# A change to a kernel

A Trainium2 kernel in raw Bass. Each change is traced through the code before it is run; then its result is given, and at the end why.

## The inputs

From the reference program:

~~~python
kernel_name = 'mk_decoder_postln_d1_seqx_r8_c7bbd2'
~~~

The reference program's inputs, by name, type and shape:

~~~text
x: float32 [8, 256, 256]
ctx_2048: float32 [8, 64, 256]
itok_BxS_0_1023: int32 [8, 256]
L0_attn_W_Q: float32 [16, 256, 128]
L0_attn_b_Q: float32 [16, 128]
L0_attn_W_K: float32 [16, 256, 128]
L0_attn_b_K: float32 [16, 128]
L0_attn_W_V: float32 [16, 256, 128]
L0_attn_b_V: float32 [16, 128]
L0_attn_W_O: float32 [16, 128, 256]
L0_attn_b_O: float32 [256]
L0_xattn_W_kvc: float32 [256, 64]
L0_xattn_W_dq: float32 [256, 96]
L0_xattn_W_uq: float32 [96, 2048]
L0_xattn_W_qr: float32 [96, 1024]
L0_xattn_W_uk: float32 [64, 2048]
L0_xattn_W_kr: float32 [64, 64]
L0_xattn_W_uv: float32 [64, 2048]
L0_xattn_W_o: float32 [2048, 256]
L0_ffn_router_w: float32 [8, 256]
L0_ffn_w_gate: float32 [8, 256, 176]
L0_ffn_w_up: float32 [8, 256, 176]
L0_ffn_w_down: float32 [8, 176, 256]
L0_ffn_sw_gate: float32 [256, 704]
L0_ffn_sw_up: float32 [256, 704]
L0_ffn_sw_down: float32 [704, 256]
L0_ffn_shared_gate_w: float32 [256]
~~~

## The kernel

This version passes the check below. Parts that the changes do not touch are left out, as marked.

~~~python
from contextlib import ExitStack
import numpy as np
import concourse.bass as bass
from concourse import mybir
ALU = mybir.AluOpType
ACT = mybir.ActivationFunctionType
F32 = mybir.dt.float32
F32R = mybir.dt.float32r
BF16 = mybir.dt.bfloat16
I32 = mybir.dt.int32
AX_X = mybir.AxisListType.X
P = 128
B, T, D = 8, 256, 256
KC = D // P
TT = T // P
NT = B * TT
H, HD = 16, 128
PAIRS = H // 2
UNITS = 2 * B
KT, KVC, QC, R = 64, 64, 96, 64
LOOKBACK = 8
E, I, SI = 8, 176, 704
GATES = E + 1
CH = -(-(E * I + SI) // P)
LAST = E * I + SI - (CH - 1) * P
GT = 512
GROUPS = B * T // GT
GTT = GT // P
RING = 4
BIG = 1e30
XSCALE = float(1.0 / np.sqrt(HD + R).astype(np.float32))
EPS = 1e-5
NEG = -1e30
def build(nc, t, out):
    ctx = ExitStack()
    with ctx:
        def sb(name, shape, dt=F32, where=ctx):
            return where.enter_context(nc.sbuf_tensor(name, shape, dt))
        def sem(name):
            return ctx.enter_context(nc.semaphore(name))
        bank = [ctx.enter_context(nc.psum_tensor(f"bank{i}", [P, 512], F32)) for i in range(8)]
# ... lines 42 to 45 left out
        ln_stats = sb("ln_stats", [P, NT, 6])
# ... lines 47 to 57 left out
        ctxT = sb("ctxT", [P, KC, B * KT], where=p0)
# ... lines 59 to 64 left out
        xcosK = sb("xcosK", [P, KT], where=p0)
        xsinK = sb("xsinK", [P, KT], where=p0)
        p2 = ExitStack()
        wqrh = sb("wqrh", [QC, PAIRS, 2 * R], F32R, where=p2)
        wqrl = sb("wqrl", [QC, PAIRS, 2 * R], F32R, where=p2)
        kvc = sb("kvc", [P, B * KT], where=p2)
        Mh = sb("Mh", [P, PAIRS, D], F32R, where=p2)
        Ml = sb("Ml", [P, PAIRS, D], F32R, where=p2)
        KPh = sb("KPh", [QC, B, H, KT], F32R, where=p2)
        KPl = sb("KPl", [QC, B, H, KT], F32R, where=p2)
        krT = sb("krT", [P, B, KT], where=p2)
        pen = sb("pen", [P, NT, KT], where=p2)
        RB = sb("RB", [P, 2 * KT], where=p2)
# ... lines 78 to 83 left out
        xrec = sb("xrec", [P, TT, H], where=p2)
        wdqh = sb("wdqh", [P, KC, QC], F32R, where=p2)
        wdql = sb("wdql", [P, KC, QC], F32R, where=p2)
        xcosQ = sb("xcosQ", [P, T], where=p2)
        xsinQ = sb("xsinQ", [P, T], where=p2)
        p2pre = ExitStack()
        wqr = sb("wqr", [QC, PAIRS, 2 * R], where=p2pre)
        AT = sb("AT", [KVC, H, QC], where=p2pre)
        krc = sb("krc", [P, B, KT], where=p2pre)
        pen2 = sb("pen2", [P, NT, KT], where=p2pre)
        p2pre.close()
        p2loop = ExitStack()
        rq = sb("rq", [P, 2, 2, 2, T], where=p2loop)
        qrT = sb("qrT", [P, PAIRS, T], where=p2loop)
        p2loop.close()
        p2.close()
        p1 = ExitStack()
        xraw = sb("xraw", [P, KC, B * T], where=p1)
# ... lines 102 to 121 left out
        V = sb("V", [P, B, TT, 2 * HD], where=p1)
# ... lines 123 to 128 left out
        zl = sb("zl", [P, 2, B, T], F32R, where=p1)
        p1.close()
        p0.close()
        p3 = ExitStack()
        guraw = sb("guraw", [P, RING, 2, KC, P], where=p3)
        dnraw = sb("dnraw", [P, RING, D], where=p3)
        p3x = ExitStack()
        xs = sb("xs", [P, TT, H, KT], where=p3x)
        xpT = sb("xpT", [P, TT, PAIRS, P], where=p3x)
        VO = sb("VO", [P, PAIRS, D], where=p3x)
# ... lines 139 to 167 left out
        p3.close()
        bQK, bS = (bank[0], bank[1]), (bank[2], bank[3])
        bT, bZ, bVO = bank[4], (bank[5], bank[7]), bank[6]
        ln_bank = (bank[5], bank[7])
        A_BANKS, KP_BANKS = (0, 1, 3, 4), (2, 0, 1, 3)
        VO_BANKS, ROT_BANKS, F_BANKS = (5, 6, 7, 0), (1, 3, 4, 5), (0, 6)
        ROTS = PAIRS // 2
        x_in = [sem(f"x_in{i}") for i in range(4)]
        y_in = sem("y_in")
# ... lines 177 to 207 left out
        yadd_done = sem("yadd_done")
        norm_done = sem("norm_done")
        rope_done = sem("rope_done")
        stat_done = sem("stat_done")
# ... lines 212 to 218 left out
        xtl_done = sem("xtl_done")
# ... lines 220 to 223 left out
        wdql_done = sem("wdql_done")
        wqrh_done = sem("wqrh_done")
        wqrl_done = sem("wqrl_done")
        zero_done = sem("zero_done")
        seg_done = sem("seg_done")
        pen_step = sem("pen_step")
        pre_mm = sem("pre_mm")
        pre_cp = sem("pre_cp")
        ml_done = sem("ml_done")
        kp_lo = sem("kp_lo")
        kr_mm = sem("kr_mm")
        kr_mul = sem("kr_mul")
        kr_done = sem("kr_done")
        raw_in = [sem(f"raw_in{i}") for i in range(RING)]
# ... lines 238 to 267 left out
        qcl_done = sem("qcl_done")
        qr_mm = sem("qr_mm")
        rq_done = sem("rq_done")
        swap_cp = sem("swap_cp")
        qr_ready = sem("qr_ready")
        bdh_done = sem("bdh_done")
        bd_ready = sem("bd_ready")
        xs_done = sem("xs_done")
        xmax_done = sem("xmax_done")
# ... lines 277 to 282 left out
        pt_cp = sem("pt_cp")
        f_done = sem("f_done")
        y2_done = sem("y2_done")
        QK, ROT, SC, NORM, TR, PV, ZLO, WO, ADD = 8, 7, 6, 5, 4, 3, 2, 1, 0
        def attention(eng, step):
            for s in range(-QK, 0):
                step(0, 0, s, 0, UNITS)
            with eng.Fori(0, PAIRS - 1) as pair:
                base = pair * UNITS
                for s in range(UNITS):
                    step(base, pair, s, 0, 2 * UNITS)
            for s in range(UNITS):
                step((PAIRS - 1) * UNITS, PAIRS - 1, s, 0, UNITS)
        def where(k):
            return k // UNITS, k % UNITS // B, k % B
        LN_GROUP = 512 // D
        def phase_one_over(eng):
            eng.wait_ge(wo_done, PAIRS * B + 8)
            eng.wait_ge(yadd_done, PAIRS * B + 1)
            eng.wait_ge(rope_done, PAIRS * UNITS)
            eng.wait_ge(zh_done, PAIRS * UNITS)
        def ln_act_std(act, n):
            act.wait_ge(mv_done, NT * (n + 1))
            act.activation(ln_std[:, :], ln_mv[:, :, 1], ACT.Sqrt, bias=eps_t[:, 0:1]).then_inc(std_done, 1)
        def ln_act_hi(act, n):
            for g in range(B):
                act.wait_ge(xt_done, B * n + g + 1)
                act.activation(xh[:, :, g * T:(g + 1) * T], ln_bank[g % 2][:, :], ACT.Copy).then_inc(xth_done, 1)
        def ln_dve_normalise(dve, n):
            dve.wait_ge(std_done, n + 1)
            dve.reciprocal(ln_rstd[:, :], ln_std[:, :]).then_inc(rstd_done, 1)
            dve.wait_ge(rstd_done, n + 1)
            for i in range(NT):
                dve.tensor_scalar(y[:, i, :], y[:, i, :], ln_mv[:, i, 0:1], ln_rstd[:, i:i + 1], ALU.subtract,
                                  ALU.mult).then_inc(xn_done, 1)
        def ln_dve_lo(dve, n):
            for g in range(B):
                dve.wait_ge(xth_done, B * n + g + 1)
                cols = slice(g * T, (g + 1) * T)
                dve.tensor_tensor(xl[:, :, cols], ln_bank[g % 2][:, :], xh[:, :, cols].bitcast(F32),
                                  ALU.subtract).then_inc(xtl_done, 1)
        def ln_pe_transpose(pe, n):
            for g in range(B):
                if g >= 2:
                    pe.wait_ge(xtl_done, B * n + g - 1)
                for i in range(TT):
                    pe.wait_ge(xn_done, NT * n + g * TT + i + 1)
                    for c in range(KC):
                        ins = pe.transpose(ln_bank[g % 2][:, c * T + i * P:c * T + (i + 1) * P],
                                           y[:, g * TT + i, c * P:(c + 1) * P], ident[:, :])
                ins.then_inc(xt_done, 1)
        XW = [(wukT[:, :, :], "wukT"), (wuqT[:, :, :], "wuqT"), (wuvT[:, :, :], "wuvT"), (wox[:, :, :], "wox"),
              (ctxT[:, :, :], "ctxT"), (wkvc[:, :, :], "wkvc"), (wkr[:, :, :], "wkr"), (wdq[:, :, :], "wdq"),
              (seg_i[:, :], "seg"), (keys[:, :], "keys"), (xcosK[:, :], "xcosK"), (xsinK[:, :], "xsinK")]
        def cross(eng, prologue, body):
            prologue()
            with eng.Fori(0, B - 1) as b:
                body(b, True)
            body(B - 1, False)
        R_STEPS = 24
        def phase_two_over(eng):
            eng.wait_ge(f_done, NT)
            eng.wait_ge(y2_done, NT + 2)
            eng.wait_ge(pt_cp, 2 * NT + 2)
        UP = 2
# ... lines 348 to 360 left out
        def rows(c):
            return P if c % CH < CH - 1 else LAST
        def reuse(eng, sem_, base, k):
            if isinstance(base, int) and base + k < 2 and k < CH:
                return
            eng.wait_ge(sem_, base + (k if k % CH == 0 else k - 1))
        block = ctx.enter_context(nc.Block())
        @block.sync
        def _(sp):
# ... lines 370 to 390 left out
                sp.dma_start(oraw[:, :, :], t["wo"][pair + 1]).then_inc(oraw_in, 16)
            phase_one_over(sp)
            sp.dma_start(wqr[:, :, :], t["wqr"]).then_inc(wqr_in, 16)
            sp.dma_start(xcosQ[:, :], t["xcosQ"]).then_inc(table_in, 16)
            sp.dma_start(xsinQ[:, :], t["xsinQ"]).then_inc(table_in, 16)
            sp.wait_ge(qr_ready, 1)
            sp.wait_ge(a_done, 1)
            for c in range(CH):
                if c >= RING:
                    sp.wait_ge(wg_ready, c - RING + 1)
                sp.dma_start(guraw[:, c % RING, :, :, :], t["wgu"][c]).then_inc(raw_in[c % RING], 16)
# ... lines 402 to 412 left out
        def _(pool):
            splits = [0]
            def split(hi, lo, raw, raw_sem, raw_count, number, ready):
                pool.wait_ge(raw_sem, raw_count)
                pool.sem_inc(passed_pool, 1)
                pool.tensor_copy(hi, raw).then_inc(w_hi, 1)
                pool.wait_ge(w_hi, number + 1)
                pool.tensor_tensor(lo, raw, hi.bitcast(F32), ALU.subtract).then_inc(ready, 1)
            def split_qk(hh, pair, number):
                split(wqkh[hh][:, :, :], wqkl[hh][:, :, :], qkraw[hh][:, :, :], qkraw_in[hh],
                      (pair + 1) * 16, number, wqk_ready)
            def split_v(pair, number):
                split(wvh[:, :, :], wvl[:, :, :], vraw[:, :, :], vraw_in, (pair + 1) * 16, number, wv_ready)
# ... lines 426 to 465 left out
            pool.tensor_tensor(wqrl[:, :, :], wqr[:, :, :], wqrh[:, :, :].bitcast(F32), ALU.subtract)\
                .then_inc(wqrl_done, 1)
            pool.wait_ge(seg_done, 1)
            every_key = keys[:, :].unsqueeze(1).broadcast_to([P, NT, KT])
            every_seg = seg[:, :].unsqueeze(2).broadcast_to([P, NT, KT])
            pool.tensor_tensor(pen[:, :, :], every_key, every_seg, ALU.subtract).then_inc(pen_step, 1)
            pool.wait_ge(pen_step, 1)
            pool.tensor_scalar(pen2[:, :, :], pen[:, :, :], 0.0, None, ALU.is_gt).then_inc(pen_step, 1)
            pool.tensor_scalar(pen[:, :, :], pen[:, :, :], float(-LOOKBACK), None, ALU.is_lt).then_inc(pen_step, 1)
            pool.wait_ge(pen_step, 3)
            pool.tensor_tensor(pen[:, :, :], pen[:, :, :], pen2[:, :, :], ALU.add).then_inc(pen_step, 1)
            pool.wait_ge(pen_step, 4)
            pool.tensor_scalar(pen[:, :, :], pen[:, :, :], NEG, None, ALU.mult).then_inc(pen_step, 1)
            pool.wait_ge(kr_mul, 2)
            pool.tensor_tensor(krT[:, :, :], krc[:, :, :], krT[:, :, :], ALU.add).then_inc(kr_done, 1)
            def rotary(b):
                for i in range(ROTS):
                    pool.wait_ge(rq_done, b * ROTS + (i + 1))
                    pool.tensor_tensor(qrT[:, 2 * i:2 * i + 2, :], rq[:, i % 2, 0, :, :], rq[:, i % 2, 1, :, :], ALU.add)\
                        .then_inc(qr_ready, 1)
            def subtract(b, j):
                pool.wait_ge(xmax_done, 2 * b + (j + 1))
                pool.tensor_tensor(xs[:, j, :, :], xs[:, j, :, :], xmax[:, j, :].unsqueeze(2).broadcast_to([P, H, KT]),
                                   ALU.subtract).then_inc(xsub_done, 1)
            def prologue():
                rotary(0)
                subtract(0, 0)
            def body(b, more):
                subtract(b, 1)
                if more:
                    rotary(b + 1)
                    subtract(b + 1, 0)
# ... lines 498 to 516 left out
        def _(act):
# ... lines 518 to 531 left out
            def step(base, pair, s, lo, hi):
# ... lines 533 to 564 left out
                if lo <= k < hi:
# ... lines 566 to 569 left out
                    act.activation(zh[:, hh, b, :], bZ[k % 2][:, 0:T], ACT.Identity,
                                   bias=bv[:, bass.ds((pair + ahead) * 2 + hh, 1)]).then_inc(zh_done, 1)
            attention(act, step)
            phase_one_over(act)
            act.wait_ge(pre_mm, 1)
            act.activation(kvc[:, :], bank[2][:, :], ACT.Copy).then_inc(pre_cp, 1)
            for g in range(4):
                act.wait_ge(pre_mm, g + 2)
                act.activation(AT[:, 4 * g:4 * g + 4, :], bank[A_BANKS[g]][0:KVC, 0:4 * QC], ACT.Copy)\
                    .then_inc(pre_cp, 1)
            ln_act_std(act, 0)
            for g in range(4):
                act.wait_ge(pre_mm, g + 6)
                act.activation(Mh[:, 2 * g:2 * g + 2, :], bank[A_BANKS[g]][:, :], ACT.Copy).then_inc(pre_cp, 1)
            for h in range(H):
                act.wait_ge(pre_mm, h + 10)
                act.activation(KPh[:, :, h, :], bank[KP_BANKS[h % 4]][0:QC, :].rearrange("p (b k) -> p b k", b=B),
                               ACT.Copy).then_inc(pre_cp, 1)
            ln_act_hi(act, 0)
            def latent(b):
                act.wait_ge(a_done, b + 1)
                act.activation(qch[:, :], bank[4][0:QC, 0:T], ACT.Copy).then_inc(qch_done, 1)
            def keys_of(b):
                act.sem_inc(passed_act, 1)
                for i in range(4):
                    r = slice(i * R // 2, (i + 1) * R // 2)
                    act.activation(RB[r, i % 2 * KT:(i % 2 + 1) * KT], krT[r, bass.ds(b, 1), :], ACT.Copy)
                for r in (slice(0, KVC), slice(KVC, P)):
                    ins = act.activation(BDh[r, r], kvc[r, bass.ds(b * KT, KT)], ACT.Copy)
                ins.then_inc(bdh_done, 1)
            def rotary(b, lo, hi):
                for i in range(lo, hi):
                    act.wait_ge(qr_mm, b * ROTS + (i + 1))
                    if not (isinstance(b, int) and b * ROTS + i < 2):
                        act.wait_ge(qr_ready, b * ROTS + (i - 1))
                    src = bank[ROT_BANKS[i]][:, :].rearrange("p (i t) -> p i t", i=2)
                    act.activation(rq[0:R, i % 2, 1, :, :], src[R:P], ACT.Copy)
                    act.activation(rq[R:P, i % 2, 1, :, :], src[0:R], ACT.Copy).then_inc(swap_cp, 1)
            def exp(b, j):
                act.wait_ge(xsub_done, 2 * b + (j + 1))
                act.activation(xs[:, j, :, :], xs[:, j, :, :], ACT.Exp).then_inc(xexp_done, 1)
            def prologue():
                act.wait_ge(pre_cp, 1)
                act.wait_ge(zero_done, 1)
                act.wait_ge(kr_done, 1)
                keys_of(0)
                latent(0)
                rotary(0, 0, ROTS)
                exp(0, 0)
            def weighted(b, lo, hi):
                for e in range(lo, hi):
                    act.wait_ge(vo_mm, 4 * b + (e + 1))
                    act.activation(VO[:, 2 * e:2 * e + 2, :], bank[VO_BANKS[e]][:, :], ACT.Copy).then_inc(vo_cp, 1)
            def transposed(b, j):
                for half in range(2):
                    act.wait_ge(e_done, 4 * b + (2 * j + half + 1))
                    act.activation(xpT[:, j, 4 * half:4 * half + 4, :], bank[6 + half][:, :], ACT.Copy)\
                        .then_inc(pt_cp, 1)
            def body(b, more):
                if more:
                    latent(b + 1)
                weighted(b, 0, 2)
                if more:
                    rotary(b + 1, 0, 2)
                weighted(b, 2, 4)
                exp(b, 1)
                transposed(b, 0)
                if more:
                    rotary(b + 1, 2, ROTS)
                    act.wait_ge(bd_ready, b + 1)
                    keys_of(b + 1)
                transposed(b, 1)
                if more:
                    exp(b + 1, 0)
# ... lines 644 to 661 left out
            def step(base, g, s, lo, hi):
                k = s + UP
                if lo <= k < hi:
                    b, r = k % CH % 2, rows(k)
                    act.wait_ge(g_done, base + (k + 1))
                    reuse(act, gut_done, base, k)
                    act.activation(act_g[0:r, b, :], bank[b][0:r, :], ACT.Silu).then_inc(silu_done, 1)
                    act.wait_ge(hf_done, base + (k + 1))
                    reuse(act, d_done, base, k)
                    act.activation(hh_[0:r, b, :], hf[0:r, b, :], ACT.Copy).then_inc(hh_done, 1)
                if s == 4 and not (isinstance(g, int) and g == 0):
                    std(g - 1)
            def std(g):
                act.wait_ge(mv_done, 2 * NT + g * GTT + GTT)
                act.sem_inc(passed_act, 1)
                cols = bass.ds(g * GTT, GTT)
                act.activation(ln_std[:, cols], ln_mv[:, cols, 1], ACT.Sqrt, bias=eps_t[:, 0:1]).then_inc(std_done, 1)
            def end(g):
                if isinstance(g, int) and g == GROUPS - 1:
                    std(g)
            mlp(act, step, end)
        @block.vector
        def _(dve):
# ... lines 685 to 691 left out
            def step(base, pair, s, lo, hi):
# ... lines 693 to 703 left out
                if lo <= k < hi and where(k)[1] == 1:
                    b = where(k)[2]
                    dve.wait_ge(wo_done, pair * B + (b + 9))
                    if early and b == 0:
                        dve.wait_ge(y_init, NT)
                    dve.wait_ge(yadd_done, pair * B + (b + 1))
                    dve.tensor_tensor(y[:, 2 * b:2 * b + 2, :], bVO[:, :], y[:, 2 * b:2 * b + 2, :],
                                      ALU.add).then_inc(yadd_done, 1)
                k = s + ZLO
                if lo <= k < hi:
                    ahead, hh, b = where(k)
                    dve.wait_ge(zh_done, base + (k + 1))
                    dve.scalar_tensor_tensor(zl[:, hh, b, :], bZ[k % 2][:, 0:T],
                                             bv[:, bass.ds((pair + ahead) * 2 + hh, 1)],
                                             zh[:, hh, b, :].bitcast(F32), ALU.add, ALU.subtract).then_inc(zl_done, 1)
                k = s + SC
                if lo <= k < hi:
# ... lines 721 to 734 left out
                if s == -1:
                    dve.wait_ge(y_in, 16)
                    for i in range(NT):
                        dve.tensor_tensor(y[:, i, :], y[:, i, :], bo[:, :], ALU.add).then_inc(y_init, 1)
                    dve.wait_ge(y_init, NT)
            attention(dve, step)
            dve.wait_ge(yadd_done, PAIRS * B + 1)
            for i in range(NT):
                dve.bn_stats(ln_stats[:, i, :], y[:, i, :]).then_inc(stat_done, 1)
            for i in range(NT):
                dve.wait_ge(stat_done, i + 1)
                dve.bn_aggr(ln_mv[:, i, :], ln_stats[:, i, :]).then_inc(mv_done, 1)
            ln_dve_normalise(dve, 0)
            phase_one_over(dve)
            for g in range(4):
                dve.wait_ge(pre_cp, g + 6)
                dve.tensor_tensor(Ml[:, 2 * g:2 * g + 2, :], bank[A_BANKS[g]][:, :], Mh[:, 2 * g:2 * g + 2, :].bitcast(F32),
                                  ALU.subtract).then_inc(ml_done, 1)
            for j, (dst, table) in enumerate(((krc, xcosK), (krT, xsinK))):
                dve.wait_ge(kr_mm, j + 1)
                dve.tensor_tensor(dst[:, :, :], bank[(5, 7)[j]][:, :].rearrange("p (b k) -> p b k", b=B),
                                  table[:, :].unsqueeze(1).broadcast_to([P, B, KT]), ALU.mult).then_inc(kr_mul, 1)
            for h in range(H):
                dve.wait_ge(pre_cp, h + 10)
                dve.tensor_tensor(KPl[:, :, h, :], bank[KP_BANKS[h % 4]][0:QC, :].rearrange("p (b k) -> p b k", b=B),
                                  KPh[:, :, h, :].bitcast(F32), ALU.subtract).then_inc(kp_lo, 1)
            ln_dve_lo(dve, 0)
            dve.sem_inc(y2_done, 2)
            def latent(b):
                dve.wait_ge(qch_done, b + 1)
                dve.tensor_tensor(qcl[:, :], bank[4][0:QC, 0:T], qch[:, :].bitcast(F32), ALU.subtract).then_inc(qcl_done, 1)
            def rotary(b, lo, hi):
                for i in range(lo, hi):
                    dve.wait_ge(swap_cp, b * ROTS + (i + 1))
                    src = bank[ROT_BANKS[i]][:, :].rearrange("p (i t) -> p i t", i=2)
                    both = lambda table: table[:, :].unsqueeze(1).broadcast_to([P, 2, T])
                    dve.tensor_tensor(rq[:, i % 2, 0, :, :], src, both(xcosQ), ALU.mult)
                    dve.tensor_tensor(rq[:, i % 2, 1, :, :], rq[:, i % 2, 1, :, :], both(xsinQ), ALU.mult)\
                        .then_inc(rq_done, 1)
            def keys_of(b):
                dve.wait_ge(bdh_done, b + 1)
                for r in (slice(0, KVC), slice(KVC, P)):
                    ins = dve.tensor_tensor(BDl[r, r], kvc[r, bass.ds(b * KT, KT)], BDh[r, r].bitcast(F32), ALU.subtract)
                ins.then_inc(bd_ready, 1)
            def softmax_in(b, j):
                n = 2 * b + (j + 1)
                dve.wait_ge(c_done, n)
                for half in range(2):
                    dve.scalar_tensor_tensor(xs[:, j, 8 * half:8 * half + 8, :],
                                             bank[2 * j + half][:, :].rearrange("p (h k) -> p h k", h=8), XSCALE,
                                             pen[:, bass.ds(2 * b + j, 1), :].broadcast_to([P, 8, KT]),
                                             ALU.mult, ALU.add).then_inc(xs_done, 1)
            def maxima(b, j):
                dve.wait_ge(xs_done, 4 * b + (2 * j + 2))
                dve.tensor_reduce(xmax[:, j, :], xs[:, j, :, :], AX_X, ALU.max).then_inc(xmax_done, 1)
            def softmax_out(b, j):
                n = 2 * b + (j + 1)
                dve.wait_ge(xexp_done, n)
                dve.tensor_reduce(xsum[:, j, :], xs[:, j, :, :], AX_X, ALU.add).then_inc(xsum_done, 1)
                dve.wait_ge(xsum_done, n)
                dve.reciprocal(xrec[:, j, :], xsum[:, j, :]).then_inc(xrec_done, 1)
                dve.wait_ge(xrec_done, n)
                dve.tensor_tensor(xs[:, j, :, :], xs[:, j, :, :], xrec[:, j, :].unsqueeze(2).broadcast_to([P, H, KT]),
                                  ALU.mult).then_inc(xp_ready, 1)
            def add(b, j):
                dve.wait_ge(f_done, 2 * b + (j + 1))
                rows = y[:, bass.ds(2 * b + j, 1), :]
                dve.tensor_tensor(rows, bank[F_BANKS[j]][:, 0:D], rows, ALU.add).then_inc(y2_done, 1)
            def stats(b):
                for j in range(TT):
                    dve.wait_ge(y2_done, 2 * b + (j + 3))
                    dve.sem_inc(passed_dve, 1)
                    dve.bn_stats(ln_stats[:, j, :], y[:, bass.ds(2 * b + j, 1), :]).then_inc(stat_done, 1)
                dve.wait_ge(stat_done, NT + 2 * b + 2)
                dve.sem_inc(passed_dve, 1)
                for j in range(TT):
                    ins = dve.bn_aggr(mv_tile[:, j, :], ln_stats[:, j, :])
                ins.then_inc(aggr_done, 1)
                dve.wait_ge(aggr_done, b + 1)
                dve.tensor_copy(ln_mv[:, bass.ds(2 * b, 2), :], mv_tile[:, 0:2, :]).then_inc(mv_done, 2)
            def prologue():
                dve.wait_ge(table_in, 32)
                dve.wait_ge(zero_done, 1)
                keys_of(0)
                latent(0)
                rotary(0, 0, ROTS)
                dve.wait_ge(pen_step, 5)
                softmax_in(0, 0)
                maxima(0, 0)
            def body(b, more):
                softmax_in(b, 1)
                if more:
                    latent(b + 1)
                maxima(b, 1)
                softmax_out(b, 0)
                if more:
                    rotary(b + 1, 0, 2)
                softmax_out(b, 1)
                if more:
                    rotary(b + 1, 2, ROTS)
                    keys_of(b + 1)
                add(b, 0)
                if more:
                    softmax_in(b + 1, 0)
                    maxima(b + 1, 0)
                add(b, 1)
                stats(b)
# ... lines 842 to 845 left out
            def then(ins):
                count[0] += 1
                ins.then_inc(r_step, 1)
                dve.wait_ge(r_step, count[0])
# ... lines 850 to 897 left out
            def normalise(g):
                dve.wait_ge(std_done, g + 3)
                dve.reciprocal(ln_rstd[:, bass.ds(g * GTT, GTT)], ln_std[:, bass.ds(g * GTT, GTT)]).then_inc(rstd_done, 1)
                dve.wait_ge(rstd_done, g + 3)
                for i in range(GTT):
                    rows_ = y[:, bass.ds(g * GTT + i, 1), :]
                    dve.tensor_scalar(rows_, rows_, ln_mv[:, bass.ds(g * GTT + i, 1), 0],
                                      ln_rstd[:, bass.ds(g * GTT + i, 1)], ALU.subtract, ALU.mult).then_inc(xn_done, 1)
# ... lines 906 to 925 left out
        def _(pe):
# ... lines 927 to 929 left out
            def three_pass(dst, lh, ll, rh, rl, first, last):
                pe.matmul(dst, lh, rh, start=first, stop=False)
                pe.matmul(dst, ll, rh, start=False, stop=False)
                return pe.matmul(dst, lh, rl, start=False, stop=last)
# ... lines 934 to 1017 left out
            for g in range(4):
                for h in range(4 * g, 4 * g + 4):
                    ins = pe.matmul(bank[A_BANKS[g]][0:KVC, h % 4 * QC:(h % 4 + 1) * QC], wukT[:, h, :], wuqT[:, h, :],
                                    start=True, stop=True)
                ins.then_inc(pre_mm, 1)
            pe.wait_ge(pre_cp, 1)
            for j in range(2):
                pe.matmul(bank[(5, 7)[j]][:, :], wkr[:, j, :], kvc[0:KVC, :], start=True, stop=True).then_inc(kr_mm, 1)
            for g in range(4):
                pe.wait_ge(pre_cp, g + 2)
                for h in range(4 * g, 4 * g + 4):
                    ins = pe.matmul(bank[A_BANKS[g]][h % 2 * 64:h % 2 * 64 + 64, h // 2 % 2 * D:(h // 2 % 2 + 1) * D],
                                    wuvT[:, h, :], wox[:, h, :], start=True, stop=True)
                ins.then_inc(pre_mm, 1)
            for h in range(H):
                pe.wait_ge(pre_cp, 9 if h < 4 else h + 6)
                if h < 4:
                    pe.wait_ge(ml_done, 4)
                else:
                    pe.wait_ge(kp_lo, h - 3)
                pe.matmul(bank[KP_BANKS[h % 4]][0:QC, :], AT[:, h, :], kvc[0:KVC, :], start=True, stop=True)\
                    .then_inc(pre_mm, 1)
            pe.wait_ge(kp_lo, H)
            pe.wait_ge(kr_mul, 2)
            ln_pe_transpose(pe, 0)
            pe.wait_ge(pre_cp, 9 + H)
            pe.wait_ge(wdql_done, 1)
            pe.wait_ge(wqrl_done, 1)
            pe.wait_ge(xtl_done, B)
            pe.sem_inc(pt_cp, 2)
            def latent(b):
                for c in range(KC):
                    ins = three_pass(bank[4][0:QC, 0:T], wdqh[:, c, :], wdql[:, c, :], xh[:, c, bass.ds(b * T, T)],
                                     xl[:, c, bass.ds(b * T, T)], c == 0, c == KC - 1)
                ins.then_inc(a_done, 1)
            def rotary(b, lo, hi):
                for i in range(lo, hi):
                    for j in range(2):
                        ins = three_pass(bank[ROT_BANKS[i]][:, j * T:(j + 1) * T], wqrh[:, 2 * i + j, :],
                                         wqrl[:, 2 * i + j, :], qch[:, :], qcl[:, :], True, True)
                    ins.then_inc(qr_mm, 1)
            def scores(b, j):
                rows = slice(j * P, (j + 1) * P)
                for half in range(2):
                    if j == 0:
                        pe.wait_ge(qr_ready, b * ROTS + (2 * half + 2))
                    if half == 0 and j == 0:
                        pe.wait_ge(y2_done, 2 * b + 1)
                    dst = bank[2 * j + half]
                    keys = (slice(None), bass.ds(b, 1), slice(8 * half, 8 * half + 8), slice(None))
                    for n, (q, k) in enumerate(((qch, KPh), (qcl, KPh), (qch, KPl))):
                        pe.matmul(dst[:, :], q[:, rows], k[keys], start=n == 0, stop=False)
                    for i in range(4):
                        ins = pe.matmul(dst[:, i * P:(i + 1) * P], qrT[:, 4 * half + i, rows], RB[:, :],
                                        start=False, stop=i == 3)
                ins.then_inc(c_done, 1)
            def transpose(b, j):
                pe.wait_ge(xp_ready, 2 * b + (j + 1))
                for half in range(2):
                    if j == 0:
                        pe.wait_ge(vo_cp, 4 * b + (2 + half))
                    else:
                        pe.wait_ge(pt_cp, 4 * b + (half + 3))
                    for i in range(4):
                        src = xs[:, j, 8 * half + 2 * i:8 * half + 2 * i + 2, :].rearrange("p h k -> p (h k)")
                        ins = pe.transpose(bank[6 + half][:, i * P:(i + 1) * P], src, ident[:, :])
                    ins.then_inc(e_done, 1)
            def output(b, j):
                pe.wait_ge(vo_cp, 4 * b + 4)
                pe.wait_ge(pt_cp, 4 * b + (2 * j + 4))
                for i in range(PAIRS):
                    ins = pe.matmul(bank[F_BANKS[j]][:, 0:D], xpT[:, j, i, :], VO[:, i, :], start=i == 0,
                                    stop=i == PAIRS - 1)
                ins.then_inc(f_done, 1)
            def weighted(b, lo, hi):
                for e in range(lo, hi):
                    if e == 1:
                        pe.wait_ge(y2_done, 2 * b + 2)
                    if e == 3:
                        pe.wait_ge(xs_done, 4 * b + 2)
                    for i in range(2):
                        ins = three_pass(bank[VO_BANKS[e]][:, i * D:(i + 1) * D], BDh[:, :], BDl[:, :],
                                         Mh[:, 2 * e + i, :], Ml[:, 2 * e + i, :], True, True)
                    ins.then_inc(vo_mm, 1)
            def prologue():
                latent(0)
                pe.wait_ge(qcl_done, 1)
                rotary(0, 0, ROTS)
                scores(0, 0)
                scores(0, 1)
            def body(b, more):
                if more:
                    latent(b + 1)
                pe.wait_ge(bd_ready, b + 1)
                weighted(b, 0, 2)
                if more:
                    pe.wait_ge(qcl_done, b + 2)
                    pe.wait_ge(xs_done, 4 * b + 4)
                    rotary(b + 1, 0, 2)
                weighted(b, 2, 4)
                transpose(b, 0)
                if more:
                    rotary(b + 1, 2, ROTS)
                output(b, 0)
                transpose(b, 1)
                if more:
                    pe.wait_ge(bd_ready, b + 2)
                    scores(b + 1, 0)
                output(b, 1)
                if more:
                    scores(b + 1, 1)
# ... lines 1129 to 1144 left out
            def combined():
                pe.wait_ge(r_step, R_STEPS)
                for i in range(NT):
                    j, n = i // 8, i % 8
                    ins = pe.transpose(bank[5 + j].bitcast(BF16)[0:3 * GATES, n * P:(n + 1) * P],
                                       cpart[:, i, :, :].rearrange("p a e -> p (a e)"), identb[:, :])
                    if n == 7:
                        ins.then_inc(comb_mm, 1)
                pe.wait_ge(comb_cp, 2)
                pe.wait_ge(sel_done, 1)
# ... lines 1155 to 1186 left out
def rope_tables():
    inv = (1.0 / np.float32(10000.0) ** (np.arange(0, HD, 2, dtype=np.float32) / HD)).astype(np.float32)
    ang = np.outer(np.arange(T, dtype=np.float32), inv).T
    scale = np.float32(HD ** -0.5)
    cos, sin = np.cos(ang), np.sin(ang)
    cos = np.concatenate([cos, cos])
    sin = np.concatenate([sin, -sin])
    return [np.ascontiguousarray(np.stack([a * scale, a], axis=1).astype(np.float32)) for a in (cos, sin)]
def layout(inp):
# ... lines 1196 to 1221 left out
    a["sel"] = np.tile((expert[None, :] == np.arange(GATES)[:, None]).astype(np.float32), (3, 1))
# ... lines 1223 to 1235 left out
    wqr = n["L0_xattn_W_qr"].reshape(QC, PAIRS, 2, 2, R // 2)
# ... lines 1237 to 1239 left out
    for name, count in (("K", KT), ("Q", T)):
        half = R // 2
        inv = (1.0 / np.float32(10000.0) ** (np.arange(half, dtype=np.float32) / half)).astype(np.float32)
        ang = (np.arange(count, dtype=np.float32)[:, None] * inv).T
        a["xcos" + name] = np.tile(np.cos(ang), (4, 1)).astype(np.float32)
        sin = np.tile(np.sin(ang), (2, 1)).astype(np.float32)
# ... lines 1246 to 1250 left out
def program(nc, arrays):
    t = {k: nc.dram_tensor("in_" + k, v.shape, mybir.dt.from_np(v.dtype), kind="ExternalInput").ap()
         for k, v in arrays.items()}
    out = nc.dram_tensor("out", (B * T, D), F32, kind="ExternalOutput").ap()
    build(nc, t, out.rearrange("(n p) d -> p n d", p=P))
def kernel(**inputs):
    import concourse.bacc as bacc
    from concourse.bass_utils import run_bass_kernel_spmd
    arrays = layout(inputs)
    nc = bacc.Bacc("TRN2", target_bir_lowering=False, num_devices=1)
    program(nc, arrays)
    r = run_bass_kernel_spmd(nc, [{"in_" + k: v for k, v in arrays.items()}], core_ids=[0])
    return r.results[0]["out"].reshape(B, T, D)
~~~

## The check

Each version is built for the chip and then run in the instruction-level simulator with its race detector on. The run must end, and the outputs must be finite and agree with the reference within bounds. A version can fail by a data race, a semaphore race, a deadlock, NaN or inf, wrong values, a read of memory that it has not written, or a refusal by the build. The simulator fills memory that was never written with NaN and refuses most reads of bytes that still belong to an earlier tile.

## Change 1, to the kernel above

~~~diff
--- before.py
+++ after.py
@@ -84,15 +84,17 @@
         xrec = sb("xrec", [P, TT, H], where=p2)
         wdqh = sb("wdqh", [P, KC, QC], F32R, where=p2)
         wdql = sb("wdql", [P, KC, QC], F32R, where=p2)
-        xcosQ = sb("xcosQ", [P, T], where=p2)
-        xsinQ = sb("xsinQ", [P, T], where=p2)
         p2pre = ExitStack()
         wqr = sb("wqr", [QC, PAIRS, 2 * R], where=p2pre)
-        AT = sb("AT", [KVC, H, QC], where=p2pre)
-        krc = sb("krc", [P, B, KT], where=p2pre)
+        AT = sb("AT", [P, H, QC], F32R, where=p2pre)
+        kvch = sb("kvch", [P, B * KT], F32R, where=p2pre)
+        kvcl = sb("kvcl", [P, B * KT], F32R, where=p2pre)
         pen2 = sb("pen2", [P, NT, KT], where=p2pre)
+        krc = ctxT[:, 0, :]
         p2pre.close()
         p2loop = ExitStack()
+        xcosQ = sb("xcosQ", [P, T], where=p2loop)
+        xsinQ = sb("xsinQ", [P, T], where=p2loop)
         rq = sb("rq", [P, 2, 2, 2, T], where=p2loop)
         qrT = sb("qrT", [P, PAIRS, T], where=p2loop)
         p2loop.close()
@@ -168,9 +170,9 @@
         p3.close()
         bQK, bS = (bank[0], bank[1]), (bank[2], bank[3])
         bT, bZ, bVO = bank[4], (bank[5], bank[7]), bank[6]
-        ln_bank = (bank[5], bank[7])
-        A_BANKS, KP_BANKS = (0, 1, 3, 4), (2, 0, 1, 3)
-        VO_BANKS, ROT_BANKS, F_BANKS = (5, 6, 7, 0), (1, 3, 4, 5), (0, 6)
+        ln_bank = (bank[6], bank[7])
+        A_BANKS, KP_BANKS = (0, 1, 3, 4), (2, 0)
+        VO_BANKS, ROT_BANKS, F_BANKS = (5, 6, 7, 0), (1, 3, 4, 5), (2, 6)
         ROTS = PAIRS // 2
         x_in = [sem(f"x_in{i}") for i in range(4)]
         y_in = sem("y_in")
@@ -231,6 +233,7 @@
         pre_cp = sem("pre_cp")
         ml_done = sem("ml_done")
         kp_lo = sem("kp_lo")
+        at_lo = sem("at_lo")
         kr_mm = sem("kr_mm")
         kr_mul = sem("kr_mul")
         kr_done = sem("kr_done")
@@ -270,6 +273,7 @@
         rq_done = sem("rq_done")
         swap_cp = sem("swap_cp")
         qr_ready = sem("qr_ready")
+        rb_done = sem("rb_done")
         bdh_done = sem("bdh_done")
         bd_ready = sem("bd_ready")
         xs_done = sem("xs_done")
@@ -304,8 +308,8 @@
         def ln_act_std(act, n):
             act.wait_ge(mv_done, NT * (n + 1))
             act.activation(ln_std[:, :], ln_mv[:, :, 1], ACT.Sqrt, bias=eps_t[:, 0:1]).then_inc(std_done, 1)
-        def ln_act_hi(act, n):
-            for g in range(B):
+        def ln_act_hi(act, n, lo=0, hi=B):
+            for g in range(lo, hi):
                 act.wait_ge(xt_done, B * n + g + 1)
                 act.activation(xh[:, :, g * T:(g + 1) * T], ln_bank[g % 2][:, :], ACT.Copy).then_inc(xth_done, 1)
         def ln_dve_normalise(dve, n):
@@ -315,14 +319,14 @@
             for i in range(NT):
                 dve.tensor_scalar(y[:, i, :], y[:, i, :], ln_mv[:, i, 0:1], ln_rstd[:, i:i + 1], ALU.subtract,
                                   ALU.mult).then_inc(xn_done, 1)
-        def ln_dve_lo(dve, n):
-            for g in range(B):
+        def ln_dve_lo(dve, n, lo=0, hi=B):
+            for g in range(lo, hi):
                 dve.wait_ge(xth_done, B * n + g + 1)
                 cols = slice(g * T, (g + 1) * T)
                 dve.tensor_tensor(xl[:, :, cols], ln_bank[g % 2][:, :], xh[:, :, cols].bitcast(F32),
                                   ALU.subtract).then_inc(xtl_done, 1)
-        def ln_pe_transpose(pe, n):
-            for g in range(B):
+        def ln_pe_transpose(pe, n, lo=0, hi=B):
+            for g in range(lo, hi):
                 if g >= 2:
                     pe.wait_ge(xtl_done, B * n + g - 1)
                 for i in range(TT):
@@ -334,6 +338,17 @@
         XW = [(wukT[:, :, :], "wukT"), (wuqT[:, :, :], "wuqT"), (wuvT[:, :, :], "wuvT"), (wox[:, :, :], "wox"),
               (ctxT[:, :, :], "ctxT"), (wkvc[:, :, :], "wkvc"), (wkr[:, :, :], "wkr"), (wdq[:, :, :], "wdq"),
               (seg_i[:, :], "seg"), (keys[:, :], "keys"), (xcosK[:, :], "xcosK"), (xsinK[:, :], "xsinK")]
+        def cross_prologue(norm, latent, key_space, rotary):
+            norm(0)
+            latent()
+            for g in range(1, B):
+                key_space(2 * g - 2)
+                key_space(2 * g - 1)
+                norm(g)
+                if 2 <= g < 2 + ROTS:
+                    rotary(g - 2)
+            key_space(H - 2)
+            key_space(H - 1)
         def cross(eng, prologue, body):
             prologue()
             with eng.Fori(0, B - 1) as b:
@@ -391,6 +406,7 @@
                 sp.dma_start(oraw[:, :, :], t["wo"][pair + 1]).then_inc(oraw_in, 16)
             phase_one_over(sp)
             sp.dma_start(wqr[:, :, :], t["wqr"]).then_inc(wqr_in, 16)
+            sp.wait_ge(wqrl_done, 1)
             sp.dma_start(xcosQ[:, :], t["xcosQ"]).then_inc(table_in, 16)
             sp.dma_start(xsinQ[:, :], t["xsinQ"]).then_inc(table_in, 16)
             sp.wait_ge(qr_ready, 1)
@@ -477,7 +493,7 @@
             pool.wait_ge(pen_step, 4)
             pool.tensor_scalar(pen[:, :, :], pen[:, :, :], NEG, None, ALU.mult).then_inc(pen_step, 1)
             pool.wait_ge(kr_mul, 2)
-            pool.tensor_tensor(krT[:, :, :], krc[:, :, :], krT[:, :, :], ALU.add).then_inc(kr_done, 1)
+            pool.tensor_tensor(krT[:, :, :], krc.rearrange("p (b k) -> p b k", b=B), krT[:, :, :], ALU.add).then_inc(kr_done, 1)
             def rotary(b):
                 for i in range(ROTS):
                     pool.wait_ge(rq_done, b * ROTS + (i + 1))
@@ -572,20 +588,22 @@
             attention(act, step)
             phase_one_over(act)
             act.wait_ge(pre_mm, 1)
+            act.activation(kvch[:, :], bank[2][:, :], ACT.Copy)
             act.activation(kvc[:, :], bank[2][:, :], ACT.Copy).then_inc(pre_cp, 1)
+            ln_act_std(act, 0)
             for g in range(4):
                 act.wait_ge(pre_mm, g + 2)
-                act.activation(AT[:, 4 * g:4 * g + 4, :], bank[A_BANKS[g]][0:KVC, 0:4 * QC], ACT.Copy)\
+                act.activation(AT[0:KVC, 4 * g:4 * g + 4, :], bank[A_BANKS[g]][0:KVC, 0:4 * QC], ACT.Copy)\
                     .then_inc(pre_cp, 1)
-            ln_act_std(act, 0)
             for g in range(4):
                 act.wait_ge(pre_mm, g + 6)
                 act.activation(Mh[:, 2 * g:2 * g + 2, :], bank[A_BANKS[g]][:, :], ACT.Copy).then_inc(pre_cp, 1)
-            for h in range(H):
+            act.wait_ge(zero_done, 1)
+            act.wait_ge(kr_done, 1)
+            def key_space(h):
                 act.wait_ge(pre_mm, h + 10)
-                act.activation(KPh[:, :, h, :], bank[KP_BANKS[h % 4]][0:QC, :].rearrange("p (b k) -> p b k", b=B),
+                act.activation(KPh[:, :, h, :], bank[KP_BANKS[h % 2]][0:QC, :].rearrange("p (b k) -> p b k", b=B),
                                ACT.Copy).then_inc(pre_cp, 1)
-            ln_act_hi(act, 0)
             def latent(b):
                 act.wait_ge(a_done, b + 1)
                 act.activation(qch[:, :], bank[4][0:QC, 0:T], ACT.Copy).then_inc(qch_done, 1)
@@ -593,7 +611,8 @@
                 act.sem_inc(passed_act, 1)
                 for i in range(4):
                     r = slice(i * R // 2, (i + 1) * R // 2)
-                    act.activation(RB[r, i % 2 * KT:(i % 2 + 1) * KT], krT[r, bass.ds(b, 1), :], ACT.Copy)
+                    ins = act.activation(RB[r, i % 2 * KT:(i % 2 + 1) * KT], krT[r, bass.ds(b, 1), :], ACT.Copy)
+                ins.then_inc(rb_done, 1)
                 for r in (slice(0, KVC), slice(KVC, P)):
                     ins = act.activation(BDh[r, r], kvc[r, bass.ds(b * KT, KT)], ACT.Copy)
                 ins.then_inc(bdh_done, 1)
@@ -609,12 +628,9 @@
                 act.wait_ge(xsub_done, 2 * b + (j + 1))
                 act.activation(xs[:, j, :, :], xs[:, j, :, :], ACT.Exp).then_inc(xexp_done, 1)
             def prologue():
-                act.wait_ge(pre_cp, 1)
-                act.wait_ge(zero_done, 1)
-                act.wait_ge(kr_done, 1)
+                cross_prologue(lambda g: ln_act_hi(act, 0, g, g + 1), lambda: latent(0), key_space,
+                               lambda i: rotary(0, i, i + 1))
                 keys_of(0)
-                latent(0)
-                rotary(0, 0, ROTS)
                 exp(0, 0)
             def weighted(b, lo, hi):
                 for e in range(lo, hi):
@@ -709,6 +725,10 @@
                     dve.wait_ge(yadd_done, pair * B + (b + 1))
                     dve.tensor_tensor(y[:, 2 * b:2 * b + 2, :], bVO[:, :], y[:, 2 * b:2 * b + 2, :],
                                       ALU.add).then_inc(yadd_done, 1)
+                    if not early and hi == UNITS:
+                        dve.wait_ge(yadd_done, pair * B + (b + 2))
+                        for i in (2 * b, 2 * b + 1):
+                            dve.bn_stats(ln_stats[:, i, :], y[:, i, :]).then_inc(stat_done, 1)
                 k = s + ZLO
                 if lo <= k < hi:
                     ahead, hh, b = where(k)
@@ -738,28 +758,30 @@
                         dve.tensor_tensor(y[:, i, :], y[:, i, :], bo[:, :], ALU.add).then_inc(y_init, 1)
                     dve.wait_ge(y_init, NT)
             attention(dve, step)
-            dve.wait_ge(yadd_done, PAIRS * B + 1)
-            for i in range(NT):
-                dve.bn_stats(ln_stats[:, i, :], y[:, i, :]).then_inc(stat_done, 1)
             for i in range(NT):
                 dve.wait_ge(stat_done, i + 1)
                 dve.bn_aggr(ln_mv[:, i, :], ln_stats[:, i, :]).then_inc(mv_done, 1)
+            phase_one_over(dve)
+            dve.wait_ge(pre_cp, 1)
+            dve.tensor_tensor(kvcl[:, :], bank[2][:, :], kvch[:, :].bitcast(F32), ALU.subtract).then_inc(at_lo, 1)
             ln_dve_normalise(dve, 0)
-            phase_one_over(dve)
+            for g in range(4):
+                dve.wait_ge(pre_cp, g + 2)
+                dve.tensor_tensor(AT[KVC:P, 4 * g:4 * g + 4, :], bank[A_BANKS[g]][0:KVC, 0:4 * QC],
+                                  AT[0:KVC, 4 * g:4 * g + 4, :].bitcast(F32), ALU.subtract).then_inc(at_lo, 1)
+            for j, (dst, table) in enumerate(((krc.rearrange("p (b k) -> p b k", b=B), xcosK), (krT[:, :, :], xsinK))):
+                dve.wait_ge(kr_mm, j + 1)
+                dve.tensor_tensor(dst, bank[(5, 7)[j]][:, :].rearrange("p (b k) -> p b k", b=B),
+                                  table[:, :].unsqueeze(1).broadcast_to([P, B, KT]), ALU.mult).then_inc(kr_mul, 1)
             for g in range(4):
                 dve.wait_ge(pre_cp, g + 6)
                 dve.tensor_tensor(Ml[:, 2 * g:2 * g + 2, :], bank[A_BANKS[g]][:, :], Mh[:, 2 * g:2 * g + 2, :].bitcast(F32),
                                   ALU.subtract).then_inc(ml_done, 1)
-            for j, (dst, table) in enumerate(((krc, xcosK), (krT, xsinK))):
-                dve.wait_ge(kr_mm, j + 1)
-                dve.tensor_tensor(dst[:, :, :], bank[(5, 7)[j]][:, :].rearrange("p (b k) -> p b k", b=B),
-                                  table[:, :].unsqueeze(1).broadcast_to([P, B, KT]), ALU.mult).then_inc(kr_mul, 1)
-            for h in range(H):
+            dve.sem_inc(y2_done, 2)
+            def key_space(h):
                 dve.wait_ge(pre_cp, h + 10)
-                dve.tensor_tensor(KPl[:, :, h, :], bank[KP_BANKS[h % 4]][0:QC, :].rearrange("p (b k) -> p b k", b=B),
+                dve.tensor_tensor(KPl[:, :, h, :], bank[KP_BANKS[h % 2]][0:QC, :].rearrange("p (b k) -> p b k", b=B),
                                   KPh[:, :, h, :].bitcast(F32), ALU.subtract).then_inc(kp_lo, 1)
-            ln_dve_lo(dve, 0)
-            dve.sem_inc(y2_done, 2)
             def latent(b):
                 dve.wait_ge(qch_done, b + 1)
                 dve.tensor_tensor(qcl[:, :], bank[4][0:QC, 0:T], qch[:, :].bitcast(F32), ALU.subtract).then_inc(qcl_done, 1)
@@ -814,10 +836,9 @@
                 dve.tensor_copy(ln_mv[:, bass.ds(2 * b, 2), :], mv_tile[:, 0:2, :]).then_inc(mv_done, 2)
             def prologue():
                 dve.wait_ge(table_in, 32)
-                dve.wait_ge(zero_done, 1)
+                cross_prologue(lambda g: ln_dve_lo(dve, 0, g, g + 1), lambda: latent(0), key_space,
+                               lambda i: rotary(0, i, i + 1))
                 keys_of(0)
-                latent(0)
-                rotary(0, 0, ROTS)
                 dve.wait_ge(pen_step, 5)
                 softmax_in(0, 0)
                 maxima(0, 0)
@@ -1024,27 +1045,20 @@
             for j in range(2):
                 pe.matmul(bank[(5, 7)[j]][:, :], wkr[:, j, :], kvc[0:KVC, :], start=True, stop=True).then_inc(kr_mm, 1)
             for g in range(4):
-                pe.wait_ge(pre_cp, g + 2)
+                pe.wait_ge(at_lo, g + 2)
                 for h in range(4 * g, 4 * g + 4):
                     ins = pe.matmul(bank[A_BANKS[g]][h % 2 * 64:h % 2 * 64 + 64, h // 2 % 2 * D:(h // 2 % 2 + 1) * D],
                                     wuvT[:, h, :], wox[:, h, :], start=True, stop=True)
                 ins.then_inc(pre_mm, 1)
-            for h in range(H):
-                pe.wait_ge(pre_cp, 9 if h < 4 else h + 6)
-                if h < 4:
-                    pe.wait_ge(ml_done, 4)
+            def key_space(h):
+                if h < 2:
+                    pe.wait_ge(at_lo, 5)
+                    pe.wait_ge(ml_done, 1)
                 else:
-                    pe.wait_ge(kp_lo, h - 3)
-                pe.matmul(bank[KP_BANKS[h % 4]][0:QC, :], AT[:, h, :], kvc[0:KVC, :], start=True, stop=True)\
-                    .then_inc(pre_mm, 1)
-            pe.wait_ge(kp_lo, H)
-            pe.wait_ge(kr_mul, 2)
-            ln_pe_transpose(pe, 0)
-            pe.wait_ge(pre_cp, 9 + H)
-            pe.wait_ge(wdql_done, 1)
-            pe.wait_ge(wqrl_done, 1)
-            pe.wait_ge(xtl_done, B)
-            pe.sem_inc(pt_cp, 2)
+                    pe.wait_ge(kp_lo, h - 1)
+                dst = bank[KP_BANKS[h % 2]][0:QC, :]
+                pe.matmul(dst, AT[:, h, :], kvch[:, :], start=True, stop=False)
+                pe.matmul(dst, AT[0:KVC, h, :], kvcl[0:KVC, :], start=False, stop=True).then_inc(pre_mm, 1)
             def latent(b):
                 for c in range(KC):
                     ins = three_pass(bank[4][0:QC, 0:T], wdqh[:, c, :], wdql[:, c, :], xh[:, c, bass.ds(b * T, T)],
@@ -1061,12 +1075,13 @@
                 for half in range(2):
                     if j == 0:
                         pe.wait_ge(qr_ready, b * ROTS + (2 * half + 2))
-                    if half == 0 and j == 0:
+                    if half == 0 and j == 1:
                         pe.wait_ge(y2_done, 2 * b + 1)
                     dst = bank[2 * j + half]
                     keys = (slice(None), bass.ds(b, 1), slice(8 * half, 8 * half + 8), slice(None))
                     for n, (q, k) in enumerate(((qch, KPh), (qcl, KPh), (qch, KPl))):
                         pe.matmul(dst[:, :], q[:, rows], k[keys], start=n == 0, stop=False)
+                    pe.wait_ge(rb_done, b + 1)
                     for i in range(4):
                         ins = pe.matmul(dst[:, i * P:(i + 1) * P], qrT[:, 4 * half + i, rows], RB[:, :],
                                         start=False, stop=i == 3)
@@ -1099,10 +1114,25 @@
                         ins = three_pass(bank[VO_BANKS[e]][:, i * D:(i + 1) * D], BDh[:, :], BDl[:, :],
                                          Mh[:, 2 * e + i, :], Ml[:, 2 * e + i, :], True, True)
                     ins.then_inc(vo_mm, 1)
+            def first_norm(g):
+                if g == 1:
+                    pe.wait_ge(kr_mul, 2)
+                ln_pe_transpose(pe, 0, g, g + 1)
+            def first_latent():
+                pe.wait_ge(wdql_done, 1)
+                pe.wait_ge(xtl_done, 1)
+                pe.wait_ge(ml_done, 4)
+                latent(0)
+            def first_rotary(i):
+                if i == 0:
+                    pe.wait_ge(qcl_done, 1)
+                    pe.wait_ge(wqrl_done, 1)
+                rotary(0, i, i + 1)
             def prologue():
-                latent(0)
-                pe.wait_ge(qcl_done, 1)
-                rotary(0, 0, ROTS)
+                cross_prologue(first_norm, first_latent, key_space, first_rotary)
+                pe.sem_inc(pt_cp, 2)
+                pe.wait_ge(kp_lo, H)
+                pe.wait_ge(xtl_done, B)
                 scores(0, 0)
                 scores(0, 1)
             def body(b, more):
@@ -1115,13 +1145,14 @@
                     pe.wait_ge(xs_done, 4 * b + 4)
                     rotary(b + 1, 0, 2)
                 weighted(b, 2, 4)
+                if more:
+                    rotary(b + 1, 2, 3)
                 transpose(b, 0)
                 if more:
-                    rotary(b + 1, 2, ROTS)
+                    rotary(b + 1, 3, ROTS)
                 output(b, 0)
                 transpose(b, 1)
                 if more:
-                    pe.wait_ge(bd_ready, b + 2)
                     scores(b + 1, 0)
                 output(b, 1)
                 if more:
~~~

### Trace

1. The diff, in order.
- Allocation: `xcosQ`, `xsinQ` move from `p2` to `p2loop`; `AT` becomes `[P, H, QC]` F32R; `kvch`, `kvcl` join `p2pre`; `krc` becomes `ctxT[:, 0, :]`.
- Banks: `ln_bank` (6, 7), `KP_BANKS` (2, 0), `F_BANKS` (2, 6).
- New semaphores `at_lo`, `rb_done`.
- `ln_act_hi`, `ln_dve_lo`, `ln_pe_transpose` take a range; the new `cross_prologue` interleaves norm, latent, key_space and rotary.
- SP waits `wqrl_done` before the Q tables. Pool reads `krc` rearranged.
- ACT writes `kvch`, moves `ln_act_std`, writes `AT[0:KVC]`, increments `rb_done`, and has a new prologue.
- DVE does `bn_stats` inside the attention step, writes `kvcl` and `AT[KVC:P]`, moves the `kr` products before `Ml`.
- PE: first-pass waits on `at_lo`, split-precision `key_space`, `scores` waits moved, new prologue, `rotary` split 2/3/4, `bd_ready` wait dropped before `scores`.

2. Does the key-space product still compute the same sum? `AT[:, h, :]` holds the high part on partitions 0-63 and the low part on 64-127. `kvch[:, :]` covers 128 partitions, and `keys_of` already uses both halves of `kvc` as copies. The first matmul gives hi·hi + lo·hi and the second adds hi·`kvcl`. The DVE write of `AT[KVC:P]` takes one PSUM input and one SBUF input, both starting at partition 0, which is legal. The arithmetic closes.

3. Counts. `pre_mm`: 1 + 4 + 4 = 9, then head h is h + 10, which matches ACT's `wait_ge(pre_mm, h + 10)`. `pre_cp`: 1 + 4 + 4, then h + 10, which matches DVE. `at_lo`: 1 for `kvcl`, then g + 2 for group g, 5 at the end; PE waits `g + 2` and 5. All agree.

4. Statistics: does `stat_done` still reach 16? The new block runs where `hi == UNITS` and `k` is in range with the second half, so in the last loop only. Eight values of b, two rows each, give 16 = NT. The definition of `early` is left out. The added wait `yadd_done >= pair * B + (b + 2)` is b + 2 within the last pair, one past the wait before the add, so it is met by that add itself. It closes on the printed lines.

5. Do the engines wait for one another for ever in the new prologue? All four use `cross_prologue` order. PE at `key_space(h)` needs `kp_lo >= h - 1`, so heads 0 to h-2; these precede on DVE. `norm(g)` needs `xtl_done >= g - 1`, given by DVE's `norm(g - 2)`. ACT's wait for `kr_done` needs `kr_mul` 2, which DVE gives before `Ml`. No cycle appears.

6. Banks in the prologue: keys use 2 and 0, norm 6 and 7, latent 4, rotary 1, 3, 4, 5. `first_norm(1)` waits `kr_mul` 2 before bank 7, and that also frees bank 5. `first_latent` waits `ml_done` 4, so banks 0, 1, 3, 4 are read. Rotary 2 reuses bank 4 after `qcl_done` 1. No conflict is found.

7. The overlay is next. `p2pre.close()` is followed by `p2loop`, so both sets start at the same address. Bytes per partition of `p2pre`:
- `wqr` 8·128·4 = 4096: 0-4096.
- `AT` 16·96·4 = 6144: 4096-10240.
- `kvch` 2048: 10240-12288.
- `kvcl` 2048: 12288-14336.
- `pen2` 4096: 14336-18432.

`p2loop`:
- `xcosQ` 0-1024, `xsinQ` 1024-2048.
- `rq` 8192: 2048-10240.
- `qrT` 8192: 10240-18432.

Both total 18432, as before both totalled 16384, so there is no growth of the overlay peak from `p2loop` over `p2pre`.

8. Do the Q tables hit live `wqr` bytes? SP now waits `wqrl_done` 1, raised by Pool's read of `wqr` into `wqrl`, which also reads `wqrh`. That closes bytes 0-2048. The DVE write of `rq[:, 0, 0]` at 2048-4096 follows `table_in` 32, hence also `wqrl_done`.

9. Does `rq` hit live `AT` bytes? `rq[:, 0, 1, :, :]` is 4096-6144. Head h of `AT` lies at 4096 + 384h, so heads 0 to 5 lie wholly or partly under it. In `cross_prologue`, g = 1 does heads 0, 1; g = 2 does heads 2, 3 and then `rotary(0)`; g = 3 does heads 4, 5. ACT in `rotary(0, 0, 1)` waits `qr_mm` 1 and skips the `qr_ready` wait because `b * ROTS + i < 2`; it then writes `act.activation(rq[0:R, i % 2, 1, :, :], ...)`. PE increments `qr_mm` in `rotary`, before issuing `key_space(4)`.

10. What orders PE's read of `AT[:, 4, :]` against that write? PE's `key_space(4)` waits `kp_lo >= 3`, that is DVE heads 0 to 2, all earlier than DVE's `rotary(0)`. ACT waits nothing from heads 4 and 5. So neither side is ordered against the other. In the old prologue PE waited `pre_cp, 9 + H` before any latent or rotary; that wait is removed.

11. Is `kvch` better protected? Pool's `rotary` waits only `rq_done` i + 1 and writes `qrT[:, 0:2, :]`, bytes 10240-12288, exactly `kvch`. PE reads `kvch[:, :]` for every head up to 15, at g = 7 and after. `qrT[:, 2:4, :]` at i = 1 covers `kvcl` likewise. Pool's wait covers none of these reads. At i = 1, `rq[:, 1]` (6144-10240) covers heads 5 to 15 while heads 6 to 15 are still to be read at g = 4 and later.

12. The other removals, briefly. `scores` gains `rb_done` b + 1 for `RB`, replacing the dropped `bd_ready` wait, and `weighted` still waits `bd_ready`. `F_BANKS` 2 moves the `y2_done` wait to j == 1, where `dst` is bank 2.

13. Weighing: counts, banks and order of waits hold, and nothing suggests a hang or a refusal. The overlay does not hold: tiles of `p2loop` are written during the prologue while `AT`, `kvch` and `kvcl` are still read by PE, with no semaphore between. Corrupted key projections could follow as wrong values, but the race detector should meet the unordered write and read first, at `rq` over `AT` heads 4 and 5. The forecast is a data race.

Verdict before the run: it fails with a data race (chance of passing: 5 in 100).

### Result

The version failed with a data race.

~~~text
RaceCondition: Single-core race (core 0)
WRITE(rq) without proper synchronization with prior op READ(AT) which is PE instruction #4293, but this WRITE is only synchronized with PE instructions through #4292.
Prior Instruction I-5388 :  PE Matmult wait:S[kp_lo]>=3 out=[dt.float32@bank2_set:[[512, 96], [1, 512]]] in=[dt.float32r@kvch_set:[[512, 128], [1, 512]], dt.float32r@AT_set+384:[[1536, 128], [1, 96]]] start_tensor_calc=True stop_tensor_calc=False tile_size=(128, 128) tile_position=(0, 0) 
Current Instruction I-1363 : ACT Activation wait:S[qr_mm]>=1 out=[dt.float32@rq_set+512:[[2048, 64], [1, 512]]] in=[dt.float32@bank1_set+32768:[[512, 64], [1, 512]], 0, 1, 0] func=ActivationFunctionType.Copy 
~~~

## Trying a fix

Step 10 found this fault. The message's WRITE(rq) at `rq_set+512` follows `qr_mm` 1, reached by PE through #4292. READ(AT) is #4293, head 4 at `AT_set+384` behind `kp_lo` 3. Step 11's `kvch` and `kvcl` reads need the same order before later rotary writes.

~~~diff
--- before.py
+++ after.py
@@ -346,8 +346,8 @@
                 key_space(2 * g - 1)
                 norm(g)
-                if 2 <= g < 2 + ROTS:
-                    rotary(g - 2)
             key_space(H - 2)
             key_space(H - 1)
+            for i in range(ROTS):
+                rotary(i)
         def cross(eng, prologue, body):
             prologue()
~~~

Every `qr_mm` increment now follows PE's head 15, so ACT's `rq` writes, then DVE's and Pool's through `swap_cp` and `rq_done`, come after all reads of `AT`, `kvch` and `kvcl`. All engines share the new order, so no cycle or count changes, and space stays the same. Norm, latent and key space stay interleaved. What remains is a second fault hidden by the first, in left-out lines or in the loop's moved waits. Chance of passing: 84 in 100.

The patched version passed the check.

The run confirms that the moved rotaries close the reported race and show no second fault; the patched version was not run on a chip. It cures the fault by order of issue, with no new wait. It gives up the interleaving of `rotary` with norm and key space. The forecast's "All engines share the new order" is false: only ACT, DVE and PE call `cross_prologue`.

## Why change 1 failed

The deciding rule, from the message and the code: a wait orders only what was issued up to the increment it waits for. Before the change, PE issued all sixteen head matmuls before `latent` and `rotary`, so the first `qr_mm` increment already came after every read of `AT`.

A chip would be harmed (not run). ACT's queue is strict FIFO by the Trainium skill's page on TensorE, and ACT writes `rq[:, 1, 1]` (8192 to 10240) before its own copy in `key_space(6)`. PE's head 10 waits `kp_lo` 9, which needs ACT's copy of head 8. Heads 10 to 15 of `AT`, read later, are therefore overwritten by that write, head 10 in part, on every schedule.

The trace in hindsight. The forecast was right. Steps 9 and 10 decided it.

Step 11 is false in "Pool's wait covers none of these reads", said of "every head up to 15": heads 0 to 3 precede `rotary(0)` on PE, so `qr_mm` 1, then `swap_cp` and `rq_done`, order them. Heads 4 to 15 remain uncovered at i = 0. Its further overlap, `qrT` over `kvch` and `kvcl`, is real by the code, though no message names it; the patched version keeps that overlay and puts every head before `rotary(0)`.

Step 5 is false in "All four use `cross_prologue` order": only ACT, DVE and PE call it, and Pool's prologue stays `rotary(0)` and `subtract(0, 0)`.

Step 4 leans on the left-out definition of `early`. The patched version left that count unchanged and passed.

To carry over. When a change interleaves two phases whose tensors share an overlay, list in bytes which late tensor covers which early one, and check that the late write's wait, directly or through other engines, reaches the last early read of those bytes.
